# Redistribution of the eight PSUM banks in the GNN edge kernel: a separate tensor for the edge-layer products and a two-bank ring for the message products

A Trainium2 kernel in raw Bass, reviewed for correctness before it was run.

## The reference

~~~python
import numpy as np
import jax
import jax.numpy as jnp
def _softmax(x, axis=-1):
    return jax.nn.softmax(x, axis=axis)
def _gelu(x):
    return jax.nn.gelu(x, approximate=True)
def _silu(x):
    return jax.nn.silu(x)
def _sigmoid(x):
    return jax.nn.sigmoid(x)
def _layernorm(x, axis=-1, eps=1e-05):
    m = jnp.mean(x, axis=axis, keepdims=True)
    v = jnp.var(x, axis=axis, keepdims=True)
    return (x - m) / jnp.sqrt(v + eps)
def _scatter_add(tgt, idx, src, axis=0):
    return tgt.at[idx].add(src)
def _segment_sum(src, seg, n):
    return jax.ops.segment_sum(src, seg, n)
kernel_name = 'mk_gnn_preln_d1_gnn_r32_d9c630'
def setup_inputs(seed: int=0):
    np.random.seed(seed)
    _w = jnp.asarray
    def _rec_inputs():
        import jax
        import jax.numpy as jnp
        _gk = jax.random.key(seed)
        x = -0.0003542 + 1 * jax.random.normal(jax.random.fold_in(_gk, 1), (500, 256), jnp.float32)
        _s = jax.random.randint(jax.random.fold_in(_gk, 2), (8000,), 0, 500, jnp.int32)
        _d = jax.random.randint(jax.random.fold_in(_gk, 3), (8000,), 0, 500, jnp.int32)
        _loop = jnp.arange(500, dtype=jnp.int32)
        src = jnp.concatenate([_s, _d, _loop])
        dst = jnp.concatenate([_d, _s, _loop])
        _o = jnp.argsort(dst, stable=True)
        src = src[_o]
        dst = dst[_o]
        edge_attr_128 = 4.82035e-05 + 0.999966 * jax.random.normal(jax.random.fold_in(_gk, 11), (16500, 128), jnp.float32)
        edge_weight = jax.random.uniform(jax.random.fold_in(_gk, 13), (16500,), jnp.float32, 0.0, 0.999951)
        return (x, src, dst, edge_attr_128, edge_weight)
    x, src, dst, edge_attr_128, edge_weight = _rec_inputs()
    def _L0_gnn_setup():
        import jax, jax.numpy as jnp
        import numpy as np
        BN_EPS = 1e-05
        def _bn(x, gamma, beta, mean, var):
            return (x - mean) / jnp.sqrt(var + BN_EPS) * gamma + beta
        key = jax.random.key(seed)
        ks = jax.random.split(key, 24)
        N, E = (500, 2000)
        D_IN, H, D_OUT, D_E, KH = (256, 64, 256, 128, 32)
        s = 0.05
        inp = {}
        inp['x'] = jax.random.normal(ks[0], (N, D_IN), jnp.float32)
        inp['edge_input'] = jax.random.normal(ks[1], (E, D_E), jnp.float32)
        inp['edge_list'] = jax.random.randint(ks[2], (E, 2), 0, N, jnp.int32)
        inp['edge_weight'] = jax.random.uniform(ks[3], (E,), jnp.float32)
        inp['w1'] = jax.random.normal(ks[4], (D_IN, H), jnp.float32) * s
        inp['b1'] = jax.random.normal(ks[5], (H,), jnp.float32) * s
        inp['kw1'] = jax.random.normal(ks[6], (D_E, KH), jnp.float32) * s
        inp['kb1'] = jax.random.normal(ks[7], (KH,), jnp.float32) * s
        inp['kw2'] = jax.random.normal(ks[8], (KH, (H + 1) * H), jnp.float32) * s
        inp['kb2'] = jax.random.normal(ks[9], ((H + 1) * H,), jnp.float32) * s
        inp['w2'] = jax.random.normal(ks[10], (H, D_OUT), jnp.float32) * s
        inp['b2'] = jax.random.normal(ks[11], (D_OUT,), jnp.float32) * s
        def bn_params(k, d):
            k1, k2, k3, k4 = jax.random.split(k, 4)
            g = 1.0 + jax.random.normal(k1, (d,), jnp.float32) * s
            b = jax.random.normal(k2, (d,), jnp.float32) * s
            m = jax.random.normal(k3, (d,), jnp.float32) * s
            v = 0.5 + jax.random.uniform(k4, (d,), jnp.float32)
            return (g, b, m, v)
        inp['g_in'], inp['be_in'], inp['m_in'], inp['v_in'] = bn_params(ks[12], D_IN)
        inp['g_msg'], inp['be_msg'], inp['m_msg'], inp['v_msg'] = bn_params(ks[13], H)
        inp['g_upd'], inp['be_upd'], inp['m_upd'], inp['v_upd'] = bn_params(ks[14], H)
        inp['g_out'], inp['be_out'], inp['m_out'], inp['v_out'] = bn_params(ks[15], D_OUT)
        return inp
    _L0_gnn_all = _L0_gnn_setup()
    _L0_gnn_in = {k: v for k, v in _L0_gnn_all.items() if k in ('w1', 'b1', 'kw1', 'kb1', 'kw2', 'kb2', 'w2', 'b2', 'g_in', 'be_in', 'm_in', 'v_in', 'g_msg', 'be_msg', 'm_msg', 'v_msg', 'g_upd', 'be_upd', 'm_upd', 'v_upd', 'g_out', 'be_out', 'm_out', 'v_out')}
    del _L0_gnn_all
    return {'x': x, 'src': src, 'dst': dst, 'edge_attr_128': edge_attr_128, 'edge_weight': edge_weight, 'L0_gnn_w1': _L0_gnn_in['w1'], 'L0_gnn_b1': _L0_gnn_in['b1'], 'L0_gnn_kw1': _L0_gnn_in['kw1'], 'L0_gnn_kb1': _L0_gnn_in['kb1'], 'L0_gnn_kw2': _L0_gnn_in['kw2'], 'L0_gnn_kb2': _L0_gnn_in['kb2'], 'L0_gnn_w2': _L0_gnn_in['w2'], 'L0_gnn_b2': _L0_gnn_in['b2'], 'L0_gnn_g_in': _L0_gnn_in['g_in'], 'L0_gnn_be_in': _L0_gnn_in['be_in'], 'L0_gnn_m_in': _L0_gnn_in['m_in'], 'L0_gnn_v_in': _L0_gnn_in['v_in'], 'L0_gnn_g_msg': _L0_gnn_in['g_msg'], 'L0_gnn_be_msg': _L0_gnn_in['be_msg'], 'L0_gnn_m_msg': _L0_gnn_in['m_msg'], 'L0_gnn_v_msg': _L0_gnn_in['v_msg'], 'L0_gnn_g_upd': _L0_gnn_in['g_upd'], 'L0_gnn_be_upd': _L0_gnn_in['be_upd'], 'L0_gnn_m_upd': _L0_gnn_in['m_upd'], 'L0_gnn_v_upd': _L0_gnn_in['v_upd'], 'L0_gnn_g_out': _L0_gnn_in['g_out'], 'L0_gnn_be_out': _L0_gnn_in['be_out'], 'L0_gnn_m_out': _L0_gnn_in['m_out'], 'L0_gnn_v_out': _L0_gnn_in['v_out']}
def reference(x, src, dst, edge_attr_128, edge_weight, L0_gnn_w1, L0_gnn_b1, L0_gnn_kw1, L0_gnn_kb1, L0_gnn_kw2, L0_gnn_kb2, L0_gnn_w2, L0_gnn_b2, L0_gnn_g_in, L0_gnn_be_in, L0_gnn_m_in, L0_gnn_v_in, L0_gnn_g_msg, L0_gnn_be_msg, L0_gnn_m_msg, L0_gnn_v_msg, L0_gnn_g_upd, L0_gnn_be_upd, L0_gnn_m_upd, L0_gnn_v_upd, L0_gnn_g_out, L0_gnn_be_out, L0_gnn_m_out, L0_gnn_v_out):
    import jax
    import jax.numpy as jnp
    def _L0_gnn_ref(x, edge_input, edge_list, edge_weight, w1, b1, kw1, kb1, kw2, kb2, w2, b2, g_in, be_in, m_in, v_in, g_msg, be_msg, m_msg, v_msg, g_upd, be_upd, m_upd, v_upd, g_out, be_out, m_out, v_out):
        import jax, jax.numpy as jnp
        import numpy as np
        BN_EPS = 1e-05
        def _bn(x, gamma, beta, mean, var):
            return (x - mean) / jnp.sqrt(var + BN_EPS) * gamma + beta
        N = x.shape[0]
        H = w1.shape[1]
        node_in = edge_list[:, 0]
        node_out = edge_list[:, 1]
        xn = _bn(x, g_in, be_in, m_in, v_in)
        layer_input = jax.nn.relu(xn)
        msg = layer_input[node_in] @ w1 + b1
        msg = jax.nn.relu(_bn(msg, g_msg, be_msg, m_msg, v_msg))
        kern = jax.nn.relu(edge_input @ kw1 + kb1) @ kw2 + kb2
        kern = kern.reshape(-1, H + 1, H)
        msg = jnp.einsum('ejk,ek->ej', kern[:, 1:, :], msg) + kern[:, 0, :]
        update = jax.ops.segment_sum(msg * edge_weight[:, None], node_out, num_segments=N)
        update = jax.nn.relu(_bn(update, g_upd, be_upd, m_upd, v_upd))
        out = update @ w2 + b2
        out = _bn(out, g_out, be_out, m_out, v_out)
        return out
    edge_index_t = jnp.stack([src, dst], axis=1)
    h = jnp.maximum(_layernorm(x, axis=-1), 0.0)
    x = x + _L0_gnn_ref(h, edge_attr_128, edge_index_t, edge_weight, L0_gnn_w1, L0_gnn_b1, L0_gnn_kw1, L0_gnn_kb1, L0_gnn_kw2, L0_gnn_kb2, L0_gnn_w2, L0_gnn_b2, L0_gnn_g_in, L0_gnn_be_in, L0_gnn_m_in, L0_gnn_v_in, L0_gnn_g_msg, L0_gnn_be_msg, L0_gnn_m_msg, L0_gnn_v_msg, L0_gnn_g_upd, L0_gnn_be_upd, L0_gnn_m_upd, L0_gnn_v_upd, L0_gnn_g_out, L0_gnn_be_out, L0_gnn_m_out, L0_gnn_v_out)
    return x
_drawn_inputs = setup_inputs
def setup_inputs(seed=0):
    import zlib
    import numpy as np
    out = dict(_drawn_inputs(seed))
    spreads = {}
    factors = {'L0_gnn_be_upd': 5.506, 'L0_gnn_m_upd': 5.249}
    for name, (base, spread) in spreads.items():
        noise = np.random.default_rng([zlib.crc32(name.encode()), seed]).standard_normal(out[name].shape)
        drawn = base * np.exp(spread * noise) if base else spread * noise
        out[name] = jnp.asarray(drawn.astype(out[name].dtype))
    for name, factor in factors.items():
        out[name] = (out[name] * factor).astype(out[name].dtype)
    return out
~~~

## The kernel before

This version failed with a data race:

~~~text
PsumBankConflict: PSUM bank conflict (core 0): Activation READ(pf) and the earlier DVE READ(pf) both use PSUM bank 0, partitions 0-31, and nothing orders them: the earlier instruction is DVE instruction #77 and engine Activation is only synchronized with DVE instructions through #72. Two engines may not access one 2048-byte PSUM bank within the same 32-partition quadrant at the same time, reads included and whether or not their bytes overlap (here partitions 0-127 on DVE and 0-127 on Activation): the bank is one single-ported RAM per partition and the hardware does not arbitrate. On trn2 the NEFF runs to completion and NRT reports TRAINIUM_NC_ERROR_TYPE_PSUM_COLLISION (NRT_EXEC_COMPLETED_WITH_ERR, code 1004), a colliding read can return corrupted data and a colliding Activation or DVE write is mostly dropped; measured for every pairing of a PE write, an Activation read or write and a DVE read or write in one block, clean across quadrants and across banks. Order the two with a semaphore wait, or put them on different banks. (neuron-cc's scheduler fences such pairs, in a pass concourse does not run; Tile serializes the accesses to each PSUM bank.)
Prior Instruction I-807 : DVE TensorTensor wait:S[front_done]>=1 out=[dt.float32@rsb_set:[[264, 128], [33, 4], [1, 32]]] in=[dt.float32@pf_set+256:[[1024, 128], [1, 128]], dt.float32@kb1b_set:[[32, 128], [0, 4], [1, 32]]] op=AluOpType.add  update:S[radd_done]++1
[cut]
~~~

~~~python
import concourse.bass as bass
from concourse import mybir
from contextlib import ExitStack
N, D, E, H, KH, DE = 500, 256, 16500, 64, 32, 128
P = 128
WIN = 7
TILES = -(-E // P)
QT = 4
GQ = 4
GT = QT * GQ
GROUPS = TILES // GT
assert TILES == GROUPS * GT + 1
SLOTS = GT * WIN
SLOTS_LAST = (GT + 1) * WIN
QUADS = GROUPS * GQ + 1
PAIRS = GROUPS * GQ * 2 + 1
C1, K1 = KH + 1, H + 1
NC, NP = 4, N // 4
SWEEPS = -(-N // WIN)
BN_EPS = LN_EPS = 1e-5
LIMIT = ((WIN - 1) / 2) ** 2 + 0.5
def gnn_kernel(nc, x, src, dst, tile_dst, slot_dst, w, ea_t, w1, kw1, kmat, w2, cols, rows, const, out):
    fp32, bf16, fp16, i32 = mybir.dt.float32, mybir.dt.bfloat16, mybir.dt.float16, mybir.dt.int32
    ALU = mybir.AluOpType
    ACT = mybir.ActivationFunctionType
    AX = mybir.AxisListType
    ds = bass.ds
    with ExitStack() as ctx:
        def sb(name, shape, dt=fp32):
            return ctx.enter_context(nc.sbuf_tensor(name, shape, dt))
        def pb(name, shape, dt=fp32):
            return ctx.enter_context(nc.psum_tensor(name, shape, dt))
        def sem(name):
            return ctx.enter_context(nc.semaphore(name))
        xs = sb("xs", [NP, NC, D])
        srcb = sb("srcb", [P, TILES * P], fp16)
        dste = sb("dste", [P, TILES], i32)
        base_i = sb("base_i", [P, TILES], i32)
        slot_i = sb("slot_i", [SLOTS_LAST, GROUPS], i32)
        we = sb("we", [P, TILES])
        ea = sb("ea", [P, GQ, QT * P])
        w1s = sb("w1s", [P, 2, H])
        kw1s = sb("kw1s", [P, KH])
        ks = sb("ks", [K1, C1, H])
        w2s = sb("w2s", [H, D])
        colp = sb("colp", [P, 17])
        rowp = sb("rowp", [K1, 5, D])
        kb1b = sb("kb1b", [P, KH])
        cst = sb("cst", [P, N + P + 2])
        iota_n, ident = cst[:, 0:N], cst[:, N:N + P]
        pcol, lcol = cst[:, N + P:N + P + 1], cst[:, N + P + 1:N + P + 2]
        var = sb("var", [P, 4])
        sd = sb("sd", [P, 4])
        rs = sb("rs", [P, 4])
        nt = sb("nt", [P, 4])
        scl = sb("scl", [P, 4])
        bia = sb("bia", [P, 4])
        varo = sb("varo", [K1, D])
        sdo = sb("sdo", [K1, D])
        rso = sb("rso", [K1, D])
        nto = sb("nto", [K1, D])
        w2e = sb("w2e", [K1, D])
        st = sb("st", [NP, NC, 6])
        mv = sb("mv", [NP, NC, 2])
        lv = sb("lv", [NP, NC])
        lsd = sb("lsd", [NP, NC])
        lrs = sb("lrs", [NP, NC])
        lnt = sb("lnt", [NP, NC])
        lnb = sb("lnb", [NP, NC])
        h = sb("h", [NP, NC, D])
        lit = sb("lit", [P, 2, N])
        mt = sb("mt", [H, N])
        m3 = sb("m3", [NP, NC, 3, H], bf16)
        mrem = sb("mrem", [NP, NC, H])
        mrem2 = sb("mrem2", [NP, NC, H])
        nid = sb("nid", [P, NC])
        base = sb("base", [P, TILES])
        rel = sb("rel", [P, TILES])
        off = sb("off", [P, TILES])
        off2 = sb("off2", [P, TILES])
        worst = sb("worst", [P, 1])
        bad = sb("bad", [P, 1])
        ones = sb("ones", [P, 1])
        flag = sb("flag", [1, 1], i32)
        ohw = sb("ohw", [P, TILES, WIN])
        slot_b = sb("slot_b", [SLOTS_LAST, GROUPS])
        slot_n = sb("slot_n", [SLOTS_LAST, GROUPS])
        oh = sb("oh", [NP, 2, NC, QT * P], bf16)
        gm = sb("gm", [P, 2, QT, K1])
        rsb = sb("rsb", [P, 2, QT, C1])
        rhs = sb("rhs", [P, 2, QT, WIN, C1])
        am = sb("am", [K1, C1, SLOTS_LAST])
        us = sb("us", [SLOTS_LAST, H])
        sel = sb("sel", [SLOTS_LAST, N])
        zer = sb("zer", [1, H + N], bf16)
        upd = sb("upd", [H, N])
        updt = sb("updt", [K1, N])
        outs = sb("outs", [NP, NC, D])
        pf = pb("pf", [P, 2, 512])
        pa = pb("pa", [P, 4, 512])
        pu = pb("pu", [P, 512])
        po = pb("po", [P, 512])
        ld = {k: sem("ld_" + k) for k in ("x", "src0", "src1", "dst", "base", "slot", "w", "w1", "kw1", "k", "w2",
                                          "cols", "rows", "kb1", "cst")}
        ea_in = [sem(f"ea_in{i}") for i in range(GQ)]
        dv = sem("dv")
        win_step = sem("win_step")
        stats_ready = sem("stats_ready")
        roots_ready = sem("roots_ready")
        scales_ready = sem("scales_ready")
        h_ready = sem("h_ready")
        hT_ready = sem("hT_ready")
        li_ready = sem("li_ready")
        z_ready = sem("z_ready")
        mt_ready = sem("mt_ready")
        mT_ready = sem("mT_ready")
        m3_ready = sem("m3_ready")
        consts_ready = sem("consts_ready")
        w2e_ready = sem("w2e_ready")
        bad_ready = sem("bad_ready")
        badsum_ready = sem("badsum_ready")
        flag_ready = sem("flag_ready")
        onehot_ready = sem("onehot_ready")
        front_done = sem("front_done")
        gm_ready = sem("gm_ready")
        radd_done = sem("radd_done")
        rhs_ready = sem("rhs_ready")
        back_done = sem("back_done")
        a_ready = sem("a_ready")
        u_done = sem("u_done")
        us_ready = sem("us_ready")
        sel_ready = sem("sel_ready")
        s5_done = sem("s5_done")
        sweep_done = sem("sweep_done")
        updt_ready = sem("updt_ready")
        out_mm = sem("out_mm")
        out_ready = sem("out_ready")
        out_sent = sem("out_sent")
        block = ctx.enter_context(nc.Block())
        def sweeps(eng, sweep):
            sweep(0)
            eng.wait_ge(flag_ready, 1)
            missed = eng.value_load(flag[0:1, 0:1], min_val=0, max_val=P)
            with eng.If(missed > 0):
                with eng.Fori(1, SWEEPS + 1) as s:
                    eng.wait_ge(sweep_done, s)
                    sweep(s)
                eng.wait_ge(sweep_done, SWEEPS + 1)
            eng.end_ifs()
        @block.sync
        def _(sp):
            def load_quad(g, q, tiles=QT):
                col = g * (GT * P) + q * (QT * P)
                sp.dma_start(ea[:, q % GQ, 0:tiles * P], ea_t[:, ds(col, tiles * P)]).then_inc(ea_in[q % GQ], 16)
            sp.dma_start(xs[:], x.rearrange("(c p) d -> p c d", p=NP)).then_inc(ld["x"], 16)
            sp.dma_start(colp[:], cols).then_inc(ld["cols"], 16)
            sp.dma_start(cst[:], const).then_inc(ld["cst"], 16)
            sp.dma_start(w1s[:], w1.rearrange("(a p) k -> p a k", p=P)).then_inc(ld["w1"], 16)
            sp.dma_start(kw1s[:], kw1).then_inc(ld["kw1"], 16)
            def sweep(s):
                for q in range(GQ):
                    load_quad(0, q)
                with sp.Fori(0, GROUPS - 1) as g:
                    for q in range(GQ):
                        sp.wait_ge(front_done, s * QUADS + g * GQ + (q + 1))
                        load_quad(g + 1, q)
                sp.wait_ge(front_done, s * QUADS + (GROUPS - 1) * GQ + 1)
                load_quad(GROUPS - 1, GQ, 1)
            sweeps(sp, sweep)
            for c in range(NC):
                sp.wait_ge(out_ready, c + 1)
                sp.dma_start(out[c * NP:(c + 1) * NP, :], outs[:, c, :]).then_inc(out_sent, 16)
            sp.wait_ge(out_sent, 16 * NC)
        @block.gpsimd
        def _(pool):
            half = GT * P
            pool.dma_start(srcb[:, 0:half], src[:, 0:half].to_broadcast([P, half])).then_inc(ld["src0"], 16)
            pool.dma_start(srcb[:, half:], src[:, half:].to_broadcast([P, TILES * P - half])).then_inc(ld["src1"], 16)
        @block.scalar
        def _(act):
            act.dma_start(rowp[:].rearrange("p a d -> p (a d)"),
                          rows[:, 0:5 * D].to_broadcast([K1, 5 * D])).then_inc(ld["rows"], 16)
            act.dma_start(dste[:], dst).then_inc(ld["dst"], 16)
            act.dma_start(base_i[:], tile_dst.to_broadcast([P, TILES])).then_inc(ld["base"], 16)
            act.dma_start(we[:], w).then_inc(ld["w"], 16)
            act.dma_start(slot_i[:], slot_dst).then_inc(ld["slot"], 16)
            act.dma_start(kb1b[:], rows[:, 5 * D:].to_broadcast([P, KH])).then_inc(ld["kb1"], 16)
            act.dma_start(ks[:], kmat).then_inc(ld["k"], 16)
            act.dma_start(w2s[:], w2).then_inc(ld["w2"], 16)
            act.wait_ge(stats_ready, 1)
            nc.scalar.activation(lsd[:], lv[:], ACT.Sqrt)
            nc.scalar.activation(sd[:], var[:], ACT.Sqrt)
            nc.scalar.activation(sdo[:], varo[:], ACT.Sqrt).then_inc(roots_ready, 1)
            act.wait_ge(scales_ready, 1)
            for c in range(NC):
                nc.scalar.activation(h[:, c, :], xs[:, c, :], ACT.Relu, scale=lrs[:, c:c + 1],
                                     bias=lnb[:, c:c + 1]).then_inc(h_ready, 1)
            act.wait_ge(scales_ready, 2)
            act.wait_ge(hT_ready, 1)
            for a in range(2):
                nc.scalar.activation(lit[:, a, :], pa[:, a, 0:N], ACT.Relu, scale=scl[:, a:a + 1],
                                     bias=bia[:, a:a + 1]).then_inc(li_ready, 1)
            act.wait_ge(z_ready, 1)
            nc.scalar.activation(mt[:], pa[0:H, 2, 0:N], ACT.Relu, scale=scl[0:H, 2:3],
                                 bias=bia[0:H, 2:3]).then_inc(mt_ready, 1)
            act.wait_ge(consts_ready, 1)
            def sweep(s):
                q0, p0, g0 = s * QUADS, s * PAIRS, s * GROUPS
                def take_messages(qi, par, tiles=QT, first=False):
                    act.wait_ge(front_done, q0 + (qi + 1))
                    if not first:
                        act.wait_ge(back_done, p0 + (qi - 1) * 2)
                    nc.scalar.copy(gm[:, par, 0:tiles, 0:H],
                                   pf[:, par, 0:tiles * H].rearrange("p (t k) -> p t k", k=H)).then_inc(gm_ready, 1)
                def take_products(qi, q, h, tiles=2):
                    act.wait_ge(back_done, p0 + qi * 2 + (h + 1))
                    for t in range(tiles):
                        slot = (q * QT + 2 * h + t) * WIN
                        ins = nc.scalar.copy(
                            am[:, :, slot:slot + WIN].rearrange("k c l -> k l c"),
                            pa[0:K1, (2 * q + h) % 4, t * WIN * C1:(t + 1) * WIN * C1]
                            .rearrange("k (l c) -> k l c", c=C1))
                    ins.then_inc(a_ready, 1)
                def take_slots(g, rows):
                    act.wait_ge(u_done, g0 + (g + 1))
                    act.wait_ge(s5_done, g0 + g)
                    nc.scalar.copy(us[0:rows, :], pu[0:rows, 0:H]).then_inc(us_ready, 1)
                def group(g, first=False, last=False):
                    for q in range(GQ):
                        qi = g * GQ + q
                        take_messages(qi + 1, (q + 1) % 2, 1 if last and q == GQ - 1 else QT, first and q == 0)
                        if q == 0 and not first:
                            take_slots(g - 1, SLOTS)
                        take_products(qi, q, 0)
                        take_products(qi, q, 1)
                take_messages(0, 0, first=True)
                group(0, first=True)
                with act.Fori(1, GROUPS - 1) as g:
                    group(g)
                group(GROUPS - 1, last=True)
                take_products(GROUPS * GQ, GQ, 0, 1)
                take_slots(GROUPS - 1, SLOTS_LAST)
            sweeps(act, sweep)
            act.wait_ge(sweep_done, 1)
            nc.scalar.activation(updt[0:H, :], upd[:], ACT.Relu, scale=scl[0:H, 3:4],
                                 bias=bia[0:H, 3:4]).then_inc(updt_ready, 1)
        @block.vector
        def _(dve):
            done = [0]
            def step(ins):
                done[0] += 1
                ins.then_inc(dv, 1)
                dve.wait_ge(dv, done[0])
            def inverse_root(r, s, v, t):
                step(nc.vector.reciprocal(r, s))
                step(nc.vector.tensor_tensor(t, r, r, ALU.mult))
                step(nc.vector.tensor_tensor(t, t, v, ALU.mult))
                step(nc.vector.tensor_scalar(t, t, -0.5, 1.5, ALU.mult, ALU.add))
                step(nc.vector.tensor_tensor(r, r, t, ALU.mult))
            dve.wait_ge(ld["x"], 16)
            for c in range(NC):
                step(nc.vector.bn_stats(st[:, c, :], xs[:, c, :]))
                step(nc.vector.bn_aggr(mv[:, c, :], st[:, c, :]))
            step(nc.vector.tensor_scalar_add(lv[:], mv[:, :, 1], LN_EPS))
            dve.wait_ge(ld["cols"], 16)
            step(nc.vector.tensor_scalar_add(var[:], colp[:, 12:16], BN_EPS))
            dve.wait_ge(ld["rows"], 16)
            nc.vector.tensor_scalar_add(varo[:], rowp[:, 3, :], BN_EPS).then_inc(stats_ready, 1)
            dve.wait_ge(roots_ready, 1)
            dve.wait_ge(stats_ready, 1)
            inverse_root(lrs[:], lsd[:], lv[:], lnt[:])
            step(nc.vector.tensor_tensor(lnb[:], mv[:, :, 0], lrs[:], ALU.mult))
            nc.vector.tensor_scalar_mul(lnb[:], lnb[:], -1.0).then_inc(scales_ready, 1)
            inverse_root(rs[:], sd[:], var[:], nt[:])
            step(nc.vector.tensor_tensor(scl[:], colp[:, 0:4], rs[:], ALU.mult))
            step(nc.vector.tensor_copy(nt[:], colp[:, 8:12]))
            step(nc.vector.tensor_tensor(nt[:, 2:3], colp[:, 10:11], colp[:, 16:17], ALU.subtract))
            step(nc.vector.tensor_tensor(nt[:], nt[:], scl[:], ALU.mult))
            nc.vector.tensor_tensor(bia[:], colp[:, 4:8], nt[:], ALU.subtract).then_inc(scales_ready, 1)
            dve.wait_ge(ld["cst"], 16)
            for c in range(NC):
                nc.vector.tensor_scalar_add(nid[:, c:c + 1], pcol, float(c * NP))
            nc.vector.memset(zer[:], 0.0)
            nc.vector.memset(ones[:], 1.0)
            nc.vector.memset(updt[H:K1, :], 1.0)
            nc.vector.memset(gm[:, :, :, H:K1], 1.0)
            nc.vector.memset(rsb[:, :, :, KH:C1], 1.0).then_inc(consts_ready, 1)
            def slot_weights():
                for l in range(WIN):
                    nc.vector.scalar_tensor_tensor(out=ohw[:, :, l], in0=rel[:], scalar=float(l), in1=we[:],
                                                   op0=ALU.is_equal, op1=ALU.mult)
                return nc.vector.tensor_scalar(slot_n[:], slot_b[:], lcol[0:SLOTS_LAST, :], None, ALU.add)
            for k in ("base", "dst", "w", "slot"):
                dve.wait_ge(ld[k], 16)
            step(nc.vector.tensor_copy(slot_b[:], slot_i[:]))
            step(nc.vector.tensor_copy(base[:], base_i[:]))
            step(nc.vector.tensor_tensor(rel[:], dste[:], base[:], ALU.subtract))
            step(slot_weights())
            mid = (WIN - 1) / 2
            step(nc.vector.tensor_scalar_add(off[:], rel[:], -mid))
            step(nc.vector.tensor_tensor(off2[:], off[:], off[:], ALU.mult))
            step(nc.vector.reduce_max(worst[:], off2[:], AX.X))
            nc.vector.tensor_scalar(bad[:], worst[:], LIMIT, None, ALU.is_gt).then_inc(bad_ready, 1)
            inverse_root(rso[:], sdo[:], varo[:], nto[:])
            step(nc.vector.tensor_tensor(rso[:], rso[:], rowp[:, 0, :], ALU.mult))
            dve.wait_ge(ld["w2"], 16)
            nc.vector.tensor_tensor(w2e[0:H, :], w2s[:], rso[0:H, :], ALU.mult)
            step(nc.vector.tensor_tensor(nto[H:K1, :], rowp[H:K1, 4, :], rowp[H:K1, 2, :], ALU.subtract))
            step(nc.vector.tensor_tensor(nto[H:K1, :], nto[H:K1, :], rso[H:K1, :], ALU.mult))
            nc.vector.tensor_tensor(w2e[H:K1, :], nto[H:K1, :], rowp[H:K1, 1, :], ALU.add).then_inc(w2e_ready, 1)
            dve.wait_ge(badsum_ready, 1)
            nc.vector.tensor_copy(flag[:], pu[0:1, 0:1]).then_inc(flag_ready, 1)
            dve.wait_ge(mT_ready, 1)
            mp = pa[0:NP, 3, 0:NC * H].rearrange("p (c k) -> p c k", k=H)
            step(nc.vector.tensor_copy(m3[:, :, 0, :], mp))
            step(nc.vector.tensor_tensor(mrem[:], mp, m3[:, :, 0, :], ALU.subtract))
            step(nc.vector.tensor_copy(m3[:, :, 1, :], mrem[:]))
            step(nc.vector.tensor_tensor(mrem2[:], mrem[:], m3[:, :, 1, :], ALU.subtract))
            nc.vector.tensor_copy(m3[:, :, 2, :], mrem2[:]).then_inc(m3_ready, 1)
            dve.wait_ge(ld["kb1"], 16)
            dve.wait_ge(consts_ready, 1)
            def sweep(s):
                q0, p0, g0 = s * QUADS, s * PAIRS, s * GROUPS
                def one_hot(g, q, qi, par, tiles=QT, first=False):
                    if not first:
                        dve.wait_ge(front_done, q0 + (qi - 1))
                    col = g * (GT * P) + q * (QT * P)
                    for c in range(NC):
                        ins = nc.vector.tensor_scalar(oh[:, par, c, 0:tiles * P], srcb[0:NP, ds(col, tiles * P)],
                                                      nid[0:NP, c:c + 1], None, ALU.is_equal)
                    ins.then_inc(onehot_ready, 1)
                def edge_layer(g, q, qi, par, tiles=QT, first=False):
                    dve.wait_ge(front_done, q0 + (qi + 1))
                    if not first:
                        dve.wait_ge(rhs_ready, q0 + (qi - 1))
                    nc.vector.tensor_tensor(
                        rsb[:, par, 0:tiles, 0:KH],
                        pf[:, par, QT * H:QT * H + tiles * KH].rearrange("p (t c) -> p t c", c=KH),
                        kb1b[:].unsqueeze(1).to_broadcast([P, tiles, KH]), ALU.add).then_inc(radd_done, 1)
                    dve.wait_ge(radd_done, q0 + (qi + 1))
                    if not first:
                        dve.wait_ge(back_done, p0 + (qi - 1) * 2)
                    for t in range(tiles):
                        ins = nc.vector.scalar_tensor_tensor(
                            out=rhs[:, par, t],
                            in0=rsb[:, par, t].unsqueeze(1).to_broadcast([P, WIN, C1]),
                            scalar=0.0,
                            in1=ohw[:, ds(g * GT + (q * QT + t), 1), :].rearrange("p t l -> p (t l)")
                            .unsqueeze(2).to_broadcast([P, WIN, C1]),
                            op0=ALU.max, op1=ALU.mult)
                    ins.then_inc(rhs_ready, 1)
                def slot_nodes(g, rows):
                    dve.wait_ge(s5_done, g0 + g)
                    nc.vector.tensor_scalar(sel[0:rows, :], iota_n[0:rows, :], slot_n[0:rows, ds(g, 1)], None,
                                            ALU.is_equal).then_inc(sel_ready, 1)
                def group(g, first=False, last=False):
                    for q in range(GQ):
                        qi = g * GQ + q
                        edge_layer(g, q, qi, q % 2, first=first and q < 2)
                        if first and q == 2 and isinstance(s, int):
                            dve.wait_ge(ld["src1"], 16)
                        if not (last and q == GQ - 1):
                            one_hot(g, q + 2, qi + 2, q % 2, 1 if last and q == GQ - 2 else QT)
                        if q == 0 and not first:
                            slot_nodes(g - 1, SLOTS)
                if isinstance(s, int):
                    dve.wait_ge(ld["src0"], 16)
                one_hot(0, 0, 0, 0, first=True)
                one_hot(0, 1, 1, 1, first=True)
                group(0, first=True)
                with dve.Fori(1, GROUPS - 1) as g:
                    group(g)
                group(GROUPS - 1, last=True)
                edge_layer(GROUPS - 1, GQ, GROUPS * GQ, 0, 1)
                slot_nodes(GROUPS - 1, SLOTS_LAST)
                dve.wait_ge(s5_done, g0 + GROUPS)
            sweep(0)
            nc.vector.tensor_copy(upd[:], po[0:H, 0:N]).then_inc(sweep_done, 1)
            dve.wait_ge(flag_ready, 1)
            missed = dve.value_load(flag[0:1, 0:1], min_val=0, max_val=P)
            with dve.If(missed > 0):
                dve.wait_ge(sweep_done, 1)
                nc.vector.memset(upd[:], 0.0)
                nc.vector.memset(base[:], float(-WIN))
                nc.vector.memset(slot_b[:], float(-WIN)).then_inc(win_step, 1)
                with dve.Fori(1, SWEEPS + 1) as s:
                    dve.wait_ge(sweep_done, s)
                    dve.wait_ge(win_step, s * 3 - 2)
                    nc.vector.tensor_scalar_add(slot_b[:], slot_b[:], float(WIN))
                    nc.vector.tensor_scalar_add(base[:], base[:], float(WIN)).then_inc(win_step, 1)
                    dve.wait_ge(win_step, s * 3 - 1)
                    nc.vector.tensor_tensor(rel[:], dste[:], base[:], ALU.subtract).then_inc(win_step, 1)
                    dve.wait_ge(win_step, s * 3)
                    slot_weights().then_inc(win_step, 1)
                    dve.wait_ge(win_step, s * 3 + 1)
                    sweep(s)
                    nc.vector.tensor_tensor(upd[:], upd[:], po[0:H, 0:N], ALU.add).then_inc(sweep_done, 1)
            dve.end_ifs()
            for c in range(NC):
                dve.wait_ge(out_mm, c + 1)
                nc.vector.tensor_tensor(outs[:, c, :], xs[:, c, :], pa[0:NP, c // 2, (c % 2) * D:(c % 2 + 1) * D],
                                        ALU.add).then_inc(out_ready, 1)
        @block.tensor
        def _(pe):
            pe.wait_ge(ld["cst"], 16)
            for c in range(NC):
                pe.wait_ge(h_ready, c + 1)
                for a in range(2):
                    ins = nc.tensor.transpose(pa[:, a, c * NP:(c + 1) * NP], h[:, c, a * P:(a + 1) * P],
                                              ident[0:NP, 0:NP])
            ins.then_inc(hT_ready, 1)
            pe.wait_ge(ld["w1"], 16)
            for a in range(2):
                pe.wait_ge(li_ready, a + 1)
                ins = nc.tensor.matmul(pa[0:H, 2, 0:N], w1s[:, a, :], lit[:, a, :], start=a == 0, stop=a == 1)
            ins.then_inc(z_ready, 1)
            pe.wait_ge(mt_ready, 1)
            for c in range(NC):
                ins = nc.tensor.transpose(pa[0:NP, 3, c * H:(c + 1) * H], mt[:, c * NP:(c + 1) * NP],
                                          ident[0:H, 0:H])
            ins.then_inc(mT_ready, 1)
            pe.wait_ge(consts_ready, 1)
            pe.wait_ge(bad_ready, 1)
            nc.tensor.matmul(pu[0:1, 0:1], bad[:], ones[:], start=True, stop=True).then_inc(badsum_ready, 1)
            pe.wait_ge(m3_ready, 1)
            pe.wait_ge(flag_ready, 1)
            pe.wait_ge(ld["kw1"], 16)
            pe.wait_ge(ld["k"], 16)
            def sweep(s):
                q0, p0, g0 = s * QUADS, s * PAIRS, s * GROUPS
                def front(g, q, qi, par, tiles=QT, first=False):
                    pe.wait_ge(ea_in[q % GQ], (s * (GROUPS + (q % GQ == 0)) + g + (q // GQ + 1)) * 16)
                    pe.wait_ge(onehot_ready, q0 + (qi + 1))
                    if not first:
                        pe.wait_ge(gm_ready, q0 + (qi - 1))
                        pe.wait_ge(radd_done, q0 + (qi - 1))
                    for t in range(tiles):
                        nc.tensor.matmul(pf[:, par, QT * H + t * KH:QT * H + (t + 1) * KH],
                                         ea[:, q % GQ, t * P:(t + 1) * P], kw1s[:], start=True, stop=True)
                    for t in range(tiles):
                        for c in range(NC):
                            for part in range(3):
                                ins = nc.tensor.matmul(pf[:, par, t * H:(t + 1) * H],
                                                       oh[:, par, c, t * P:(t + 1) * P], m3[:, c, part, :],
                                                       start=c == 0 and part == 0, stop=c == NC - 1 and part == 2)
                    ins.then_inc(front_done, 1)
                def back(qi, q, h, par, tiles=2, first=False):
                    if h == 0:
                        pe.wait_ge(gm_ready, q0 + (qi + 1))
                        pe.wait_ge(rhs_ready, q0 + (qi + 1))
                    if not first:
                        pe.wait_ge(a_ready, p0 + qi * 2 + (h - 3))
                    for t in range(2 * h, 2 * h + tiles):
                        ins = nc.tensor.matmul(pa[0:K1, (2 * q + h) % 4, (t % 2) * WIN * C1:(t % 2 + 1) * WIN * C1],
                                               gm[:, par, t, :], rhs[:, par, t].rearrange("p l c -> p (l c)"),
                                               start=True, stop=True)
                    ins.then_inc(back_done, 1)
                def slot_sums(g, rows, pairs):
                    pe.wait_ge(a_ready, p0 + g * (2 * GQ) + pairs)
                    pe.wait_ge(us_ready, g0 + g)
                    for c in range(C1):
                        ins = nc.tensor.matmul(pu[0:rows, 0:H], am[:, c, 0:rows], ks[:, c, :],
                                               start=c == 0, stop=c == C1 - 1)
                    ins.then_inc(u_done, 1)
                def scatter(g, rows, last=False):
                    pe.wait_ge(us_ready, g0 + (g + 1))
                    pe.wait_ge(sel_ready, g0 + (g + 1))
                    nc.tensor.matmul(po[0:H, 0:N], us[0:rows, :], sel[0:rows, :], start=False, stop=last,
                                     skip_group_check=True).then_inc(s5_done, 1)
                def group(g, first=False, last=False):
                    for q in range(GQ):
                        qi = g * GQ + q
                        if last and q == GQ - 1:
                            front(g, GQ, qi + 1, 0, 1)
                        elif q == GQ - 1:
                            front(g + 1, 0, qi + 1, 0)
                        else:
                            front(g, q + 1, qi + 1, (q + 1) % 2, first=first and q == 0)
                        if not first and q == 0:
                            slot_sums(g - 1, SLOTS, 2 * GQ)
                        if not first and q == 1:
                            scatter(g - 1, SLOTS)
                        for h in range(2):
                            back(qi, q, h, q % 2, first=first and q < 2)
                nc.tensor.matmul(po[0:H, 0:N], zer[:, 0:H], zer[:, H:], start=True, stop=False,
                                 skip_group_check=True)
                front(0, 0, 0, 0, first=True)
                group(0, first=True)
                with pe.Fori(1, GROUPS - 1) as g:
                    group(g)
                group(GROUPS - 1, last=True)
                back(GROUPS * GQ, GQ, 0, 0, 1)
                slot_sums(GROUPS - 1, SLOTS_LAST, 2 * GQ + 1)
                scatter(GROUPS - 1, SLOTS_LAST, last=True)
            sweeps(pe, sweep)
            pe.wait_ge(updt_ready, 1)
            pe.wait_ge(w2e_ready, 1)
            for c in range(NC):
                nc.tensor.matmul(pa[0:NP, c // 2, (c % 2) * D:(c % 2 + 1) * D], updt[:, c * NP:(c + 1) * NP], w2e[:],
                                 start=True, stop=True).then_inc(out_mm, 1)
def kernel(x, src, dst, edge_attr_128, edge_weight, **params):
    import numpy as np
    import concourse.bacc as bacc
    from concourse import mybir as mb
    from concourse.bass_utils import run_bass_kernel_spmd
    p = {k[len("L0_gnn_"):]: np.asarray(v) for k, v in params.items()}
    src, dst, w = np.asarray(src), np.asarray(dst), np.asarray(edge_weight)
    pad = TILES * P - E
    dst = np.concatenate([dst, np.repeat(dst[-1:], pad)])
    w = np.concatenate([w, np.zeros(pad, w.dtype)])
    first_edge = (GT * np.arange(GROUPS)[None, :] + np.arange(SLOTS_LAST)[:, None] // WIN) * P
    kern = np.concatenate([p["kw2"], p["kb2"][None]]).reshape(C1, K1, H)
    kmat = np.concatenate([kern[:, 1:, :].transpose(2, 0, 1), kern[None, :, 0, :]])
    wide = lambda v: np.concatenate([v, np.zeros(P - H, v.dtype)])
    cols = [c for k in ("g", "be", "m", "v") for c in
            (p[k + "_in"][:P], p[k + "_in"][P:], wide(p[k + "_msg"]), wide(p[k + "_upd"]))] + [wide(p["b1"])]
    rows = [p[k + "_out"] for k in ("g", "be", "m", "v")] + [p["b2"], p["kb1"]]
    part = np.arange(P)
    const = np.concatenate([np.tile(np.arange(N), (P, 1)), np.eye(P), part[:, None], part[:, None] % WIN],
                           axis=1).astype(np.float32)
    arrays = {
        "x": np.asarray(x),
        "src": np.concatenate([src, np.zeros(pad, src.dtype)])[None, :],
        "dst": dst.reshape(TILES, P).T,
        "tile_dst": dst[None, ::P],
        "slot_dst": dst[first_edge],
        "w": w.reshape(TILES, P).T,
        "ea_t": np.concatenate([np.asarray(edge_attr_128), np.zeros((pad, DE), np.float32)]).T,
        "w1": p["w1"], "kw1": p["kw1"], "kmat": kmat, "w2": p["w2"],
        "cols": np.stack(cols, axis=1), "rows": np.concatenate(rows)[None, :], "const": const,
    }
    arrays = {"in_" + k: np.ascontiguousarray(v) for k, v in arrays.items()}
    nc = bacc.Bacc("TRN2", target_bir_lowering=False, num_devices=1)
    args = [nc.dram_tensor(k, v.shape, mb.dt.from_np(v.dtype), kind="ExternalInput").ap() for k, v in arrays.items()]
    args.append(nc.dram_tensor("out_x", (N, D), mb.dt.float32, kind="ExternalOutput").ap())
    gnn_kernel(nc, *args)
    r = run_bass_kernel_spmd(nc, [arrays], core_ids=[0])
    return r.results[0]["out_x"]
~~~

## The change

The change gives the edge-layer products their own PSUM tensor `pr`, so that ScalarE reads gathered messages from `pf` while VectorE reads edge features from another bank. To stay within eight banks, the product buffer `pa` shrinks from four banks to two, indexed by the pair half `h`. The `a_ready` wait in `back` is tightened to match. The setup stages (transposes of `h`, the first dense layer, the transpose of `mt`) now use `pr` and the two-bank `pa`.

~~~diff
--- before.py
+++ after.py
@@ -96,9 +96,10 @@
         upd = sb("upd", [H, N])
         updt = sb("updt", [K1, N])
         outs = sb("outs", [NP, NC, D])
         pf = pb("pf", [P, 2, 512])
-        pa = pb("pa", [P, 4, 512])
+        pr = pb("pr", [P, 2, 512])
+        pa = pb("pa", [P, 2, 512])
         pu = pb("pu", [P, 512])
         po = pb("po", [P, 512])
         ld = {k: sem("ld_" + k) for k in ("x", "src0", "src1", "dst", "base", "slot", "w", "w1", "kw1", "k", "w2",
                                           "cols", "rows", "kb1", "cst")}
@@ -197,12 +198,12 @@
                                      bias=lnb[:, c:c + 1]).then_inc(h_ready, 1)
             act.wait_ge(scales_ready, 2)
             act.wait_ge(hT_ready, 1)
             for a in range(2):
-                nc.scalar.activation(lit[:, a, :], pa[:, a, 0:N], ACT.Relu, scale=scl[:, a:a + 1],
+                nc.scalar.activation(lit[:, a, :], pr[:, a, 0:N], ACT.Relu, scale=scl[:, a:a + 1],
                                      bias=bia[:, a:a + 1]).then_inc(li_ready, 1)
             act.wait_ge(z_ready, 1)
-            nc.scalar.activation(mt[:], pa[0:H, 2, 0:N], ACT.Relu, scale=scl[0:H, 2:3],
+            nc.scalar.activation(mt[:], pa[0:H, 0, 0:N], ACT.Relu, scale=scl[0:H, 2:3],
                                  bias=bia[0:H, 2:3]).then_inc(mt_ready, 1)
             act.wait_ge(consts_ready, 1)
             def sweep(s):
                 q0, p0, g0 = s * QUADS, s * PAIRS, s * GROUPS
@@ -217,9 +218,9 @@
                     for t in range(tiles):
                         slot = (q * QT + 2 * h + t) * WIN
                         ins = nc.scalar.copy(
                             am[:, :, slot:slot + WIN].rearrange("k c l -> k l c"),
-                            pa[0:K1, (2 * q + h) % 4, t * WIN * C1:(t + 1) * WIN * C1]
+                            pa[0:K1, h, t * WIN * C1:(t + 1) * WIN * C1]
                             .rearrange("k (l c) -> k l c", c=C1))
                     ins.then_inc(a_ready, 1)
                 def take_slots(g, rows):
                     act.wait_ge(u_done, g0 + (g + 1))
@@ -310,9 +311,9 @@
             nc.vector.tensor_tensor(w2e[H:K1, :], nto[H:K1, :], rowp[H:K1, 1, :], ALU.add).then_inc(w2e_ready, 1)
             dve.wait_ge(badsum_ready, 1)
             nc.vector.tensor_copy(flag[:], pu[0:1, 0:1]).then_inc(flag_ready, 1)
             dve.wait_ge(mT_ready, 1)
-            mp = pa[0:NP, 3, 0:NC * H].rearrange("p (c k) -> p c k", k=H)
+            mp = pa[0:NP, 1, 0:NC * H].rearrange("p (c k) -> p c k", k=H)
             step(nc.vector.tensor_copy(m3[:, :, 0, :], mp))
             step(nc.vector.tensor_tensor(mrem[:], mp, m3[:, :, 0, :], ALU.subtract))
             step(nc.vector.tensor_copy(m3[:, :, 1, :], mrem[:]))
             step(nc.vector.tensor_tensor(mrem2[:], mrem[:], m3[:, :, 1, :], ALU.subtract))
@@ -334,9 +335,9 @@
                     if not first:
                         dve.wait_ge(rhs_ready, q0 + (qi - 1))
                     nc.vector.tensor_tensor(
                         rsb[:, par, 0:tiles, 0:KH],
-                        pf[:, par, QT * H:QT * H + tiles * KH].rearrange("p (t c) -> p t c", c=KH),
+                        pr[:, par, 0:tiles * KH].rearrange("p (t c) -> p t c", c=KH),
                         kb1b[:].unsqueeze(1).to_broadcast([P, tiles, KH]), ALU.add).then_inc(radd_done, 1)
                     dve.wait_ge(radd_done, q0 + (qi + 1))
                     if not first:
                         dve.wait_ge(back_done, p0 + (qi - 1) * 2)
@@ -405,19 +406,19 @@
             pe.wait_ge(ld["cst"], 16)
             for c in range(NC):
                 pe.wait_ge(h_ready, c + 1)
                 for a in range(2):
-                    ins = nc.tensor.transpose(pa[:, a, c * NP:(c + 1) * NP], h[:, c, a * P:(a + 1) * P],
+                    ins = nc.tensor.transpose(pr[:, a, c * NP:(c + 1) * NP], h[:, c, a * P:(a + 1) * P],
                                               ident[0:NP, 0:NP])
             ins.then_inc(hT_ready, 1)
             pe.wait_ge(ld["w1"], 16)
             for a in range(2):
                 pe.wait_ge(li_ready, a + 1)
-                ins = nc.tensor.matmul(pa[0:H, 2, 0:N], w1s[:, a, :], lit[:, a, :], start=a == 0, stop=a == 1)
+                ins = nc.tensor.matmul(pa[0:H, 0, 0:N], w1s[:, a, :], lit[:, a, :], start=a == 0, stop=a == 1)
             ins.then_inc(z_ready, 1)
             pe.wait_ge(mt_ready, 1)
             for c in range(NC):
-                ins = nc.tensor.transpose(pa[0:NP, 3, c * H:(c + 1) * H], mt[:, c * NP:(c + 1) * NP],
+                ins = nc.tensor.transpose(pa[0:NP, 1, c * H:(c + 1) * H], mt[:, c * NP:(c + 1) * NP],
                                           ident[0:H, 0:H])
             ins.then_inc(mT_ready, 1)
             pe.wait_ge(consts_ready, 1)
             pe.wait_ge(bad_ready, 1)
@@ -434,9 +435,9 @@
                     if not first:
                         pe.wait_ge(gm_ready, q0 + (qi - 1))
                         pe.wait_ge(radd_done, q0 + (qi - 1))
                     for t in range(tiles):
-                        nc.tensor.matmul(pf[:, par, QT * H + t * KH:QT * H + (t + 1) * KH],
+                        nc.tensor.matmul(pr[:, par, t * KH:(t + 1) * KH],
                                          ea[:, q % GQ, t * P:(t + 1) * P], kw1s[:], start=True, stop=True)
                     for t in range(tiles):
                         for c in range(NC):
                             for part in range(3):
@@ -448,11 +449,11 @@
                     if h == 0:
                         pe.wait_ge(gm_ready, q0 + (qi + 1))
                         pe.wait_ge(rhs_ready, q0 + (qi + 1))
                     if not first:
-                        pe.wait_ge(a_ready, p0 + qi * 2 + (h - 3))
+                        pe.wait_ge(a_ready, p0 + qi * 2 + (h - 1))
                     for t in range(2 * h, 2 * h + tiles):
-                        ins = nc.tensor.matmul(pa[0:K1, (2 * q + h) % 4, (t % 2) * WIN * C1:(t % 2 + 1) * WIN * C1],
+                        ins = nc.tensor.matmul(pa[0:K1, h, (t % 2) * WIN * C1:(t % 2 + 1) * WIN * C1],
                                                gm[:, par, t, :], rhs[:, par, t].rearrange("p l c -> p (l c)"),
                                                start=True, stop=True)
                     ins.then_inc(back_done, 1)
                 def slot_sums(g, rows, pairs):
@@ -480,9 +481,9 @@
                             slot_sums(g - 1, SLOTS, 2 * GQ)
                         if not first and q == 1:
                             scatter(g - 1, SLOTS)
                         for h in range(2):
-                            back(qi, q, h, q % 2, first=first and q < 2)
+                            back(qi, q, h, q % 2, first=first and q < 1)
                 nc.tensor.matmul(po[0:H, 0:N], zer[:, 0:H], zer[:, H:], start=True, stop=False,
                                  skip_group_check=True)
                 front(0, 0, 0, 0, first=True)
                 group(0, first=True)
~~~

## The check

The check is the build for the chip, then a run in the instruction-level simulator with its race detector on. The run must end, and the outputs must be finite and agree with the reference within bounds. The ways it can end:

A. it passes
B. a data race: two accesses to the same memory (SBUF, PSUM or DRAM) that nothing orders, a PSUM bank conflict among them
C. a semaphore race: a wait that different increments can meet, or an increment or clear that is not ordered with a wait and can change what the wait sees
D. deadlock or hang: instructions wait on each other for ever, whether the build finds the cycle, the simulator stops, or the run times out
E. NaN or inf turns up in an output or on the way
F. wrong values: finite, but they differ from the reference by more than the check allows
G. a read of memory that was never written or still holds another tile's data, or an access out of bounds
H. the build refuses the kernel: no space, an operand or instruction that the hardware rules do not allow, or a check of the builder such as low-precision accumulation
I. the chip stops the program with an error

## The review, before the run

**Space.** `pf` 2, `pr` 2, `pa` 2, `pu` 1 and `po` 1 make eight banks, exactly what PSUM has. SBUF is unchanged.

**The reported conflict.** ScalarE now reads only `pf[:, par, 0:tiles * H]`, and VectorE reads only `pr[:, par, 0:tiles * KH]`. Before rewriting parity `par`, `front(qi)` waits for `gm_ready` and `radd_done` at `q0 + (qi - 1)`. Those are the reads of quad qi-2. Safe.

**The two-bank `pa` ring.**
- `take_products(qi, h)` is increment 2qi+h+1 of `a_ready`.
- `back(qi, h)` overwrites what `take_products(qi-1, h)` read, which is increment 2qi+h-1. The wait is `p0 + qi * 2 + (h - 1)`, an exact match.
- `first` now covers only q = 0 of group 0.
- The tail `back(32, GQ, 0, ...)` uses bank 0 and waits for 63, the read of quad 31, half 0. Safe.

**Deadlock.** PE runs front(qi+1), then back(qi,0) and back(qi,1). ScalarE runs take_messages(qi+1), then both product reads of qi. take_messages(qi+1) needs front(qi+1) and back(qi-1). back(qi) needs the product reads of qi-1, which come earlier in ScalarE's order. No cycle.

`slot_sums(g-1)` needs `a_ready` 8g, which is the last read of group g-1. Its reader `take_slots` follows front 4g+1. No cycle there either.

**Setup reuse.**
- `pr` is read for `lit`, and PE passes `li_ready` 2 before `front` writes it.
- `pa[0]` is read for `mt`, and PE waits for `mt_ready`.
- `pa[1]` is read by VectorE as `mp`, and PE waits for `m3_ready` before `back`.
- `pu` is read for `flag`, and PE waits for `flag_ready` before `slot_sums`.

**`am`, `us`, `sel`, `po`.** `take_slots` waits for `u_done` before `am` is rewritten. `us` and `sel` wait for `s5_done`. `po` is read only after `s5_done` reaches 8. Safe.

**DMA.** `ea_in[0]` receives 9 loads and the tail waits for 9*16. Only one load per semaphore is in flight. `out_sent` is awaited at its full 64.

**Extents and the fallback.** There are 129 tiles, and slots 112 to 118 serve the last one. A tile of 128 edges at about 33 edges per node fits a window of 7, so the extra sweeps should not run.

**Least trust: the output stage.** PE runs four matmuls into `pa[0:NP, c // 2, (c % 2) * D:(c % 2 + 1) * D]`. Each increments `out_mm`, and PE waits for nothing between them.
- D is 256 fp32, or 1024 bytes, so c = 0 and c = 1 share bank 0. c = 2 and c = 3 share bank 1.
- VectorE does `dve.wait_ge(out_mm, c + 1)` and reads the same slice. With c = 0 it is synchronised with PE only through the first matmul.
- The second matmul writes columns 256 to 511 of that bank on partitions 0 to 124, with no edge to or from this read. PE never waits for `out_ready`.
- Whichever side the simulator executes first, the other is unordered with it. The columns are disjoint, but that does not help. The Trainium skill's page "PSUM — Partial Sum Buffer" says a TensorE write and a VectorE read on one bank and quadrant collide even at disjoint columns.

The earlier report used the same rule ("whether or not their bytes overlap"). It stopped at VectorE instruction 77, the first edge layer, so this tail had never been examined. The diff leaves these lines untouched. A repair would have VectorE wait for `out_mm` 2 before the first pair and 4 before the second, or place consecutive chunks on different banks with a wait before reuse.

Nothing earlier looks likely to stop the run first.

Chances: A 4%, B 90%, C 1%, D 2%, E 0.5%, F 1%, G 0.5%, H 1%, I 0%.

Forecast: B

## The result

The version failed with a data race.

~~~text
PsumBankConflict: PSUM bank conflict (core 0): DVE READ(pa) and the earlier PE WRITE(pa) both use PSUM bank 4, partitions 0-31, and nothing orders them: the earlier instruction is PE instruction #2096 and engine DVE is only synchronized with PE instructions through #2095. Two engines may not access one 2048-byte PSUM bank within the same 32-partition quadrant at the same time, reads included and whether or not their bytes overlap (here partitions 0-124 on PE and 0-124 on DVE): the bank is one single-ported RAM per partition and the hardware does not arbitrate. On trn2 the NEFF runs to completion and NRT reports TRAINIUM_NC_ERROR_TYPE_PSUM_COLLISION (NRT_EXEC_COMPLETED_WITH_ERR, code 1004), a colliding read can return corrupted data and a colliding Activation or DVE write is mostly dropped; measured for every pairing of a PE write, an Activation read or write and a DVE read or write in one block, clean across quadrants and across banks. Order the two with a semaphore wait, or put them on different banks. (neuron-cc's scheduler fences such pairs, in a pass concourse does not run; Tile serializes the accesses to each PSUM bank.)
Prior Instruction I-3732 :  PE Matmult out=[dt.float32@pa_set+256:[[1024, 125], [1, 256]]] in=[dt.float32@w2e_set:[[256, 65], [1, 256]], dt.float32@updt_set+125:[[500, 65], [1, 125]]] start_tensor_calc=True stop_tensor_calc=True tile_size=(128, 128) tile_position=(0, 0)  update:S[out_mm]++1
Current Instruction I-1657 : DVE TensorTensor wait:S[out_mm]>=1 out=[dt.float32@outs_set:[[1024, 125], [1, 256]]] in=[dt.float32@xs_set:[[1024, 125], [1, 256]], dt.float32@pa_set:[[1024, 125], [1, 256]]] op=AluOpType.add  update:S[out_ready]++1
~~~

## The repair

A later version passed the same check. Against the failing version:

~~~diff
--- before.py
+++ after.py
@@ -399,7 +399,7 @@
             dve.end_ifs()
             for c in range(NC):
                 dve.wait_ge(out_mm, c + 1)
-                nc.vector.tensor_tensor(outs[:, c, :], xs[:, c, :], pa[0:NP, c // 2, (c % 2) * D:(c % 2 + 1) * D],
+                nc.vector.tensor_tensor(outs[:, c, :], xs[:, c, :], (pf, pr)[c // 2][0:NP, c % 2, 0:D],
                                         ALU.add).then_inc(out_ready, 1)
         @block.tensor
         def _(pe):
@@ -497,7 +497,7 @@
             pe.wait_ge(updt_ready, 1)
             pe.wait_ge(w2e_ready, 1)
             for c in range(NC):
-                nc.tensor.matmul(pa[0:NP, c // 2, (c % 2) * D:(c % 2 + 1) * D], updt[:, c * NP:(c + 1) * NP], w2e[:],
+                nc.tensor.matmul((pf, pr)[c // 2][0:NP, c % 2, 0:D], updt[:, c * NP:(c + 1) * NP], w2e[:],
                                  start=True, stop=True).then_inc(out_mm, 1)
 def kernel(x, src, dst, edge_attr_128, edge_weight, **params):
     import numpy as np
~~~

## Which parts matter

Each of these was run through the same check:

- only the part of the repair at lines 402 to 402 (from `nc.vector.tensor_tensor(outs[:, c, :], xs[:, c, :], pa[0:NP, c // 2, (`) of the failing version: gave wrong values ("output 0 (500, 256): relative error 8.403e-01 (under 2e-2 is asked for); farthest at (282, 190): 3.675603151321411 for -4.071141242980957")
- only the part of the repair at lines 500 to 500 (from `nc.tensor.matmul(pa[0:NP, c // 2, (c % 2) * D:(c % 2 + 1) * D], updt[:`) of the failing version: read memory that it had not written, or went out of bounds ("RuntimeError: Attempt to read data for psum tensor pa (id: 3) accessed memory that's partially uninitialized")

## Why

**The fault.** The output stage puts two result chunks in each PSUM bank and lets VectorE start on the first while TensorE may still be writing the second. TensorE runs `nc.tensor.matmul(pa[0:NP, c // 2, (c % 2) * D:(c % 2 + 1) * D], ...)` for c = 0 to 3, each with `.then_inc(out_mm, 1)`, and waits for nothing between them. VectorE runs `dve.wait_ge(out_mm, c + 1)` and then reads the same slice.

**The arithmetic.** D is 256 fp32 values, which is 1024 bytes, so chunks 0 and 1 fill one 2048-byte bank and chunks 2 and 3 fill the next. The tensors are allocated as `pf` (two banks), `pr` (two) and then `pa`, so `pa[:, 0]` is bank 4, the bank the message names.

The prior instruction writes `pa_set+256` and takes `updt_set+125`. With NP = 125 that is c = 1. The current instruction is VectorE's read at `pa_set` with `wait:S[out_mm]>=1`, which is c = 0. That wait orders VectorE after the first matmul, PE instruction #2095, and says nothing about the next one, #2096. The second matmul writes columns 256 to 511 while VectorE reads 0 to 255, both on partitions 0 to 124. The rule goes by bank and quadrant, so disjoint columns do not separate them. Chunks 2 and 3 have the same shape in `pa[:, 1]`, but the run stopped before reporting on them.

**What the change did.** It split `pf` and `pr`, which removed the earlier ScalarE and VectorE conflict. The two output-stage lines are the same before and after, and in the old four-bank `pa` they also packed two chunks into a bank. The earlier run stopped in the edge layer before reaching them.

**The repair.** Both sides now use `(pf, pr)[c // 2][0:NP, c % 2, 0:D]`, which gives the four chunks four different banks. VectorE's wait for `out_mm` c + 1 covers the only matmul of this stage that writes the bank it reads, and later matmuls write other banks.

Those banks are free by then. TensorE waits for `updt_ready`, which ScalarE raises after its last reads of `pf` and after `sweep_done`. VectorE raises `sweep_done` after its last read of `pr`. This is a cure by placement, not a silencing of the check.

**The parts.** Both lines are needed.
- With only the VectorE line, TensorE writes `pa` while VectorE reads what earlier stages left in `pf` and `pr`. The bank conflict is gone, but the output has a relative error of 8.403e-01. Separating the banks without moving the producer replaces the race with a read of stale data.
- With only the TensorE line, VectorE reads `pa`, which nothing in the output stage fills. The setup matmul writes 64 partitions of `pa[:, 0]` and the products write 65 (`0:K1`), so partitions 65 to 124 of that bank were never written. The run stops with "accessed memory that's partially uninitialized".

**Another repair, not run.** Keep `pa` and have VectorE wait for `out_mm` 2 before chunks 0 and 1, and for 4 before chunks 2 and 3.

**Not settled.** Whether a second conflict would have been reported for chunks 2 and 3 in the failing version.

## On a chip

Yes, it could do harm: the Trainium skill's PSUM page says that a TensorE write and a VectorE read on one bank and quadrant at the same time raise PSUM_COLLISION (status 1004), even on disjoint columns, and that colliding reads mostly return wrong data. TensorE issues the second matmul with no wait after the first, just when VectorE is released to read, so overlap is likely; no chip run is shown.

## The review in hindsight

The review was right in letter and in place. The deciding step was to put D in bytes, "c = 0 and c = 1 share bank 0", and then to compare VectorE's wait of `c + 1` with the matmuls that TensorE issues unprompted. It also read an unchanged stage with the same rule that the earlier report had stated.

The two fixes it offered are a wait for the pair (not run) and a spread over different banks. The repair that passed is of the second kind, with four banks, so no bank is used twice.

One statement is loose. "It stopped at VectorE instruction 77" names the earlier of the two conflicting instructions; the run stopped at the Activation read. The conclusion that the output stage had not been examined still holds.

## What to carry to other kernels

When a bank conflict is fixed in one loop, check every other stage for the same pattern, including lines the change does not touch, because the first report ends the run. Convert each PSUM slice to bytes and ask which instructions of other engines touch the same 2048-byte bank and quadrant. A wait for the write of one slice does not cover a later write to another slice of that bank. When results move to other banks, move the writer and the reader together: here either one alone gave wrong values or an uninitialised read.
